# A change to a kernel

A Trainium2 kernel in raw Bass. Each change is traced through the code before it is run; then its result is given, and at the end why.

## The inputs

From the reference program:

~~~python
kernel_name = 'mk_early_fusion_embed_d1_tok_img512_r4_e080c5'
~~~

The reference program's inputs, by name, type and shape:

~~~text
x: float32 [16, 32, 32, 29]
x_txt: int32 [16, 77]
L0_tok_W: float32 [29, 128]
L0_txt_pos_table: float32 [512, 128]
L0_txt_nest_table: float32 [16, 128]
L0_txt_seg_table: float32 [8, 128]
L0_txt_W: float32 [384, 128]
L0_attn_kernel: float32 [24, 128, 64]
L0_attn_head_kernel: float32 [512, 128]
L0_ffn_ln_scale: float32 [128]
L0_ffn_ln_bias: float32 [128]
L0_ffn_shared_in_w: float32 [512, 128]
L0_ffn_shared_out_w: float32 [128, 256]
L0_ffn_shared_out_b: float32 [128]
L0_ffn_expert_in_w: float32 [512, 128]
L0_ffn_expert_out_weight: float32 [8, 128, 256]
L0_ffn_expert_out_bias: float32 [8, 128]
L0_ffn_group_gate_w: float32 [2, 128]
L0_ffn_expert_gate_w: float32 [8, 128]
L0_ffn_group_bias: float32 [2]
L0_ffn_expert_bias: float32 [8]
~~~

## The kernel

This version passes the check below. Parts that the changes do not touch are left out, as marked.

~~~python
from contextlib import ExitStack
import numpy as np
import concourse.bass as bass
from concourse import mybir
from concourse.alu_op_type import AluOpType as ALU
F32 = mybir.dt.float32
F32R = mybir.dt.float32r
I32 = mybir.dt.int32
ACT = mybir.ActivationFunctionType
AX = mybir.AxisListType
P = 128
B, HW, F = 16, 1024, 29
TXT = 77
T = HW + TXT
TP = T + 1
IMG = HW // P
NT = IMG + 1
TW = NT * P
D = 128
H, DH = 8, 64
PAIRS = H // 2
CHUNK = 368
CHUNKS = [(0, CHUNK), (CHUNK, CHUNK), (2 * CHUNK, TP - 2 * CHUNK)]
NC = len(CHUNKS)
STEPS = NC * NT
ALL = PAIRS * STEPS
GW = 3 * P
E, EG, HID = 8, 4, 256
KC = HID // P
HALF = H * DH // 2
EPS = 1e-5
NEST, SEG = 16, 8
LANES = 4
SB = 3
NP = 3
PROJ = [4 + j for j in range(NT)]
STATS, TURN, GATE, WEIGHTS = 13, 18, 22, 25
EMBED = 60
MAXROW = 23
STORE = 102
PAUSE = ("pause",)
DIV = 4
def rows(t):
    return P if t < IMG else TXT
def queries(j):
    return P if j < IMG else TP - IMG * P
LOAD = {"v": (48, 0, 36), "qk": (48, 95, 130), "max": (16, 50, 0), "maxrow": (10, 50, 0), "sum": (65, 0, 36),
        "proj": (88, 20, 0), "turn1": (30, 50, 50), "turn2": (30, 0, 50), "gate": (60, 180, 0),
        "count": (30, 0, 50), "up": (48, 60, 20), "upx": (48, 60, 36), "shared": (66, 20, 0),
        "expert": (135, 155, 0), "turnx": (20, 0, 40), "embed": (90, 70, 0)}
STEP = (130, 0, 70)
EVEN_MAX, EVEN_V, EVEN_POST = (0, 1, 0), (1, 0, 0), (1, 0.5, 0)
def projections(p):
    return [("qk", p, "kq"[n % 2], n // 2) for n in range(2 * NC)]
def maxima(p):
    units, first_need, seen = [], {}, set()
    for n in range(1, 2 * NC):
        c0, cw = CHUNKS[(n - 1) // 2]
        new = [("max", p, i, j, c) for i in range(2) for j in range(NT) for c in range(n // 2 + 1)
               if j * P + queries(j) <= c0 + cw and (i, j, c) not in seen]
        seen |= {u[2:] for u in new}
        first_need[new[0]] = projections(p)[0 if n == 1 else n:n + 1]
        units += new
    return units, first_need
def load(u):
    return LOAD["upx" if u[0] == "up" and u[2:] == (1, u[3], 1) else u[0]]
# ... lines 67 to 69 left out
    def put(s, u):
        at[s].append(u)
        used[s] = [a + b for a, b in zip(used[s], load(u))]
        if u[0] == "sum":
            for part in range(DIV + 1):
                used[s + 1 + part][1] += 63 if part < DIV else 45
        if load(u) == LOAD["upx"]:
            used[s + 2][1] += 50
    def fill(units, first, last, weights):
        def weighted(loads):
            return sum(w * x for w, x in zip(weights, loads))
# ... lines 81 to 148 left out
        self.before = before
# ... lines 150 to 159 left out
    def after(self, times):
        return [b + times * u for b, u in zip(self.before, self.uses)]
    def value(self, it, u):
        k = self.bank[u]
        return it * self.uses[k] + self.before[k] + self.order[u]
def fusion_kernel(nc, x, x_txt, tok_w, pos, nest, seg, txt_w, attn_w, head_w, ln_scale, ln_bias,
# ... lines 166 to 168 left out
    text_dram = nc.dram_tensor("text_rows", (B, TXT, D), F32, kind="Internal").ap()
    resid_dram = nc.dram_tensor("resid_rows", (B, P, NT * D), F32, kind="Internal").ap()
    def sb(stack, name, shape, dt=F32):
        return stack.enter_context(nc.sbuf_tensor(name, shape, dt))
    def sem(name):
        return ctx.enter_context(nc.semaphore(name))
    scores = ctx.enter_context(nc.psum_tensor("scores", [P, SB, 512], F32))
    o_ps = ctx.enter_context(nc.psum_tensor("o_ps", [P, 512], F32))
    work = ctx.enter_context(nc.psum_tensor("work", [P, LANES, 512], F32))
# ... lines 178 to 184 left out
    up_hi = sb(ctx, "up_hi", [P, 2, 4, P], F32R)
    up_lo = sb(ctx, "up_lo", [P, 2, 4, P], F32R)
    down_hi = sb(ctx, "down_hi", [P, KC, E * D], F32R)
    down_lo = sb(ctx, "down_lo", [P, KC, E * D], F32R)
    down_sh = sb(ctx, "down_sh", [P, KC, D])
    gate_w = sb(ctx, "gate_w", [P, 2 + E])
    gate_b = sb(ctx, "gate_b", [P, 2 + E])
# ... lines 192 to 197 left out
    s_pool = sem("s_pool")
    s_turned = sem("s_turned")
    s_taken = sem("s_taken")
    s_dve = sem("s_dve")
    s_hi = sem("s_hi")
    s_stored = sem("s_stored")
    s_chain = sem("s_chain")
    with ExitStack() as tmp:
        attn_raw = sb(tmp, "attn_raw", [P, 3 * H, DH])
        in_raw = sb(tmp, "in_raw", [P, 2, 4, D])
        out_raw = sb(tmp, "out_raw", [P, 1 + E, HID])
        gates_raw = sb(tmp, "gates_raw", [2 + E, D])
        pos_raw = sb(tmp, "pos_raw", [TXT, D])
        tab_raw = sb(tmp, "tab_raw", [NEST + SEG, D])
        txt_wr = sb(tmp, "txt_wr", [P, 3, D])
        turned = sb(tmp, "turned", [P, 4, 512])
        tabs_n = sb(tmp, "tabs_n", [P, NEST + SEG])
        tabs_s = sb(tmp, "tabs_s", [P, NEST + SEG])
        pos_t = sb(tmp, "pos_t", [P, TXT])
        base = sb(tmp, "base", [TXT, D])
        rows24 = sb(tmp, "rows24", [NEST + SEG, D])
        tok_i = sb(tmp, "tok_i", [B, TXT], I32)
        tok = sb(tmp, "tok", [B, TXT])
        opens = sb(tmp, "opens", [B, TXT])
        closes = sb(tmp, "closes", [B, TXT])
        one_b = sb(tmp, "one_b", [B, TXT])
        runs = sb(tmp, "runs", [B, TXT])
        low = sb(tmp, "low", [B, TXT])
        idx = sb(tmp, "idx", [B, 2, TXT])
        idx_t = sb(tmp, "idx_t", [TXT, 2, B])
        iota_e = sb(tmp, "iota_e", [TXT, NEST])
        onehot = sb(tmp, "onehot", [TXT, B, NEST + SEG])
        hot_t = sb(tmp, "hot_t", [NEST + SEG, B, TXT])
        text_h = sb(tmp, "text_h", [TXT, B, D])
        block = tmp.enter_context(nc.Block())
        N_ZEROED = 4
        @block.gpsimd
        def _(pool):
            nc.gpsimd.memset(ident[:], 0.0).then_inc(s_pool, 1)
            pool.wait_ge(s_pool, 1)
            nc.gpsimd.affine_select(out=ident[:], in_=ident[:], compare_op=ALU.not_equal, fill=1.0,
                                    base=0, pattern=[[-1, P]], channel_multiplier=1).then_inc(s_pool, 1)
            nc.gpsimd.iota(iota_e[:], pattern=[[1, NEST]], base=0, channel_multiplier=0,
                           allow_small_or_imprecise_dtypes=True).then_inc(s_pool, 1)
        @block.sync
        def _(sp):
            sp.dma_start(tok_i[:], x_txt).then_inc(loaded, 16)
            sp.dma_start(pos_raw[:], pos[0:TXT, :]).then_inc(raw_loaded, 16)
            sp.dma_start(tab_raw[0:NEST, :], nest).then_inc(raw_loaded, 16)
            sp.dma_start(tab_raw[NEST:NEST + SEG, :], seg).then_inc(raw_loaded, 16)
            sp.dma_start(txt_wr[:], txt_w.rearrange("(a p) n -> p a n", p=P)).then_inc(raw_loaded, 16)
            sp.dma_start(gates_raw[0:2, :], group_w).then_inc(raw_loaded, 16)
            sp.dma_start(gates_raw[2:2 + E, :], expert_w).then_inc(raw_loaded, 16)
            sp.dma_start(in_raw[:, 0], sh_in.rearrange("(a p) n -> p a n", p=P)).then_inc(raw_loaded, 16)
            sp.dma_start(in_raw[:, 1], ex_in.rearrange("(a p) n -> p a n", p=P)).then_inc(raw_loaded, 16)
            sp.dma_start(out_raw[:, 0], sh_out).then_inc(raw_loaded, 16)
            sp.dma_start(out_raw[:, 1:], ex_out.rearrange("e p n -> p e n")).then_inc(raw_loaded, 16)
            sp.dma_start(attn_raw[:], attn_w.rearrange("a p n -> p a n")).then_inc(raw_loaded, 16)
            sp.dma_start(wo[:], head_w.rearrange("(a p) n -> p a n", p=P)).then_inc(raw_loaded, 16)
            sp.dma_start(ln_cols[:, 0:1], ln_scale.rearrange("(p a) -> p a", a=1)).then_inc(raw_loaded, 16)
            sp.dma_start(ln_cols[:, 1:2], ln_bias.rearrange("(p a) -> p a", a=1)).then_inc(raw_loaded, 16)
            sp.dma_start(gate_b[:, 0:2], group_b.rearrange("(a n) -> a n", a=1).broadcast_to((P, 2))).then_inc(raw_loaded, 16)
            sp.dma_start(gate_b[:, 2:2 + E], expert_b.rearrange("(a n) -> a n", a=1).broadcast_to((P, E))).then_inc(raw_loaded, 16)
            sp.wait_ge(zeroed, N_ZEROED)
            for q in range(4):
                sp.dma_start(bias_rows[32 * q:32 * q + E, q, :], ex_out_b).then_inc(raw_loaded, 16)
                sp.dma_start(bias_rows[32 * q + E:32 * q + E + 1, q, :],
                             sh_out_b.rearrange("(a n) -> a n", a=1)).then_inc(raw_loaded, 16)
                sp.dma_start(tok_blocks[32 * q:32 * q + F, q, :], tok_w).then_inc(raw_loaded, 16)
            sp.wait_ge(s_taken, 11)
            sp.dma_start(text_dram.rearrange("b t d -> t b d"), text_h[:]).then_inc(s_stored, 16)
            sp.wait_ge(s_stored, 16)
            sp.wait_ge(raw_loaded, 16 * 28)
# ... lines 271 to 273 left out
        groups = [turns[n:n + 4] for n in range(0, len(turns), 4)]
        NG = len(groups)
        @block.tensor
        def _(pe):
            pe.wait_ge(raw_loaded, 16 * 28)
            pe.wait_ge(s_pool, 2)
            nc.tensor.transpose(work[:, 0, 0:2 + E], gates_raw[:], ident[0:2 + E, 0:2 + E])
            nc.tensor.transpose(work[:, 0, 16:16 + TXT], pos_raw[:], ident[0:TXT, 0:TXT])
            nc.tensor.transpose(work[:, 0, 128:128 + NEST + SEG], tab_raw[:],
                                ident[0:NEST + SEG, 0:NEST + SEG]).then_inc(s_turned, 1)
            pe.wait_ge(s_dve, 1)
            nc.tensor.transpose(work[0:TXT, 1, 0:B], idx[:, 0, :], ident[0:B, 0:B])
            nc.tensor.transpose(work[0:TXT, 1, B:2 * B], idx[:, 1, :], ident[0:B, 0:B]).then_inc(s_turned, 1)
            pe.wait_ge(s_taken, 1)
            nc.tensor.matmul(work[0:TXT, 2, 0:D], pos_t[:], txt_wr[:, 0, :], start=True, stop=True)
            nc.tensor.matmul(work[0:NEST + SEG, 2, D:2 * D], tabs_n[:], txt_wr[:, 1, :], start=True, stop=False)
            nc.tensor.matmul(work[0:NEST + SEG, 2, D:2 * D], tabs_s[:], txt_wr[:, 2, :],
                             start=False, stop=True).then_inc(s_turned, 1)
            pe.wait_ge(s_taken, 3)
            for g in range(4):
                for i in range(4):
                    last = nc.tensor.transpose(work[0:NEST + SEG, g, i * TXT:(i + 1) * TXT],
                                               onehot[:, 4 * g + i, :], ident[0:TXT, 0:TXT])
                last.then_inc(s_turned, 1)
            for g in range(4):
                pe.wait_ge(s_taken, 4 + g)
                for i in range(4):
                    last = nc.tensor.matmul(work[0:TXT, g, i * D:(i + 1) * D],
                                            hot_t[:, 4 * g + i, :], rows24[:], start=True, stop=True)
                last.then_inc(s_turned, 1)
            for g, group in enumerate(groups):
                pe.wait_ge(s_taken, 8 + g)
                for i, (src, _) in enumerate(group):
                    last = nc.tensor.transpose(work[:, g % LANES, i * P:(i + 1) * P], src, ident[:])
                last.then_inc(s_turned, 1)
        @block.scalar
        def _(act):
            act.wait_ge(raw_loaded, 16 * 28)
            v = attn_raw[:].rearrange("p (h w) n -> p w h n", w=3)
            nc.scalar.copy(wqk_hi[:, 0], v[:, 0])
            nc.scalar.copy(wqk_hi[:, 1], v[:, 1])
            nc.scalar.copy(wv_hi[:].rearrange("p (h n) -> p h n", h=H), v[:, 2]).then_inc(s_hi, 1)
        @block.vector
        def _(dve):
            nc.vector.memset(bias_rows[:], 0.0).then_inc(zeroed, 1)
            nc.vector.memset(tok_blocks[:], 0.0).then_inc(zeroed, 1)
            nc.vector.memset(ones[:], 1.0).then_inc(zeroed, 1)
            nc.vector.memset(one_b[:], 1.0).then_inc(zeroed, 1)
            done = [0]
            chain = s_chain
            def then(ins):
                done[0] += 1
                ins.then_inc(chain, 1)
                dve.wait_ge(chain, done[0])
            dve.wait_ge(loaded, 16)
            dve.wait_ge(zeroed, N_ZEROED)
            then(nc.vector.tensor_copy(tok[:], tok_i[:]))
            for mark, codes in ((opens, (40.0, 123.0, 91.0)), (closes, (41.0, 125.0, 93.0))):
                then(nc.vector.tensor_scalar(mark[:], tok[:], codes[0], None, ALU.is_equal))
                for code in codes[1:]:
                    then(nc.vector.scalar_tensor_tensor(out=mark[:], in0=tok[:], scalar=code, in1=mark[:],
                                                        op0=ALU.is_equal, op1=ALU.add))
            then(nc.vector.tensor_tensor(opens[:], opens[:], closes[:], ALU.subtract))
            then(nc.vector.tensor_tensor_scan(runs[:], one_b[:], opens[:], 0.0, ALU.mult, ALU.add))
            then(nc.vector.tensor_tensor_scan(low[:], runs[:], runs[:], 0.0, ALU.min, ALU.min))
            then(nc.vector.tensor_tensor(opens[:], runs[:], low[:], ALU.subtract))
            then(nc.vector.tensor_scalar(idx[:, 0, :], opens[:], 0.0, float(NEST - 1), ALU.max, ALU.min))
            then(nc.vector.tensor_scalar(closes[:], tok[:], 39990.0, None, ALU.is_gt))
# ... lines 342 to 346 left out
            nc.vector.tensor_copy(idx[:, 1, :], low[:]).then_inc(s_dve, 1)
            dve.wait_ge(s_turned, 1)
            nc.vector.tensor_copy(gate_w[:], work[:, 0, 0:2 + E])
            nc.vector.tensor_copy(pos_t[:], work[:, 0, 16:16 + TXT])
            nc.vector.memset(tabs_n[:, NEST:], 0.0)
            nc.vector.memset(tabs_s[:, 0:NEST], 0.0)
            nc.vector.tensor_copy(tabs_n[:, 0:NEST], work[:, 0, 128:128 + NEST])
            nc.vector.tensor_copy(tabs_s[:, NEST:], work[:, 0, 128 + NEST:128 + NEST + SEG]).then_inc(s_taken, 1)
            dve.wait_ge(s_turned, 2)
            then(nc.vector.tensor_copy(idx_t[:].rearrange("p a b -> p (a b)"), work[0:TXT, 1, 0:2 * B]))
            dve.wait_ge(s_pool, 3)
            for w, (a, n) in enumerate(((0, NEST), (NEST, SEG))):
                last = nc.vector.tensor_tensor(onehot[:, :, a:a + n],
                                               idx_t[:, w, :].unsqueeze(2).broadcast_to((TXT, B, n)),
                                               iota_e[:, 0:n].unsqueeze(1).broadcast_to((TXT, B, n)), ALU.is_equal)
            last.then_inc(s_taken, 1)
            dve.wait_ge(s_turned, 3)
            then(nc.vector.tensor_copy(base[:], work[0:TXT, 2, 0:D]))
            nc.vector.tensor_copy(rows24[:], work[0:NEST + SEG, 2, D:2 * D]).then_inc(s_taken, 1)
            for g in range(4):
                dve.wait_ge(s_turned, 4 + g)
                nc.vector.tensor_copy(hot_t[:, 4 * g:4 * g + 4, :].rearrange("p a b -> p (a b)"),
                                      work[0:NEST + SEG, g, 0:4 * TXT]).then_inc(s_taken, 1)
            for g in range(4):
                dve.wait_ge(s_turned, 8 + g)
                nc.vector.tensor_tensor(text_h[:, 4 * g:4 * g + 4, :],
                                        work[0:TXT, g, :].rearrange("p (a b) -> p a b", a=4),
                                        base[:].unsqueeze(1).broadcast_to((TXT, 4, D)), ALU.add).then_inc(s_taken, 1)
            for g, group in enumerate(groups):
                dve.wait_ge(s_turned, 12 + g)
                n = len(group) * P
                then(nc.vector.tensor_copy(turned[:, g % 4, 0:n], work[:, g % LANES, 0:n]))
                if g < 2:
                    then(nc.vector.tensor_copy(up_hi[:, g].rearrange("p a n -> p (a n)"), turned[:, g % 4, :]))
                    nc.vector.tensor_tensor(up_lo[:, g].rearrange("p a n -> p (a n)"), turned[:, g % 4, :],
                                            up_hi[:, g].rearrange("p a n -> p (a n)"), ALU.subtract).then_inc(s_taken, 1)
                    continue
                for i in range(len(group)):
                    m = 4 * (g - 2) + i
                    e, k = m // KC, m % KC
                    src = turned[:, g % 4, i * P:(i + 1) * P]
                    if e == 0:
                        ins = nc.vector.tensor_copy(down_sh[:, k, :], src)
                    else:
                        hi, lo = down_hi[:, k, (e - 1) * D:e * D], down_lo[:, k, (e - 1) * D:e * D]
                        then(nc.vector.tensor_copy(hi, src))
                        ins = nc.vector.tensor_tensor(lo, src, hi, ALU.subtract)
                    if i < len(group) - 1:
                        then(ins)
                ins.then_inc(s_taken, 1)
            dve.wait_ge(s_hi, 1)
            v = attn_raw[:].rearrange("p (h w) n -> p w h n", w=3)
            nc.vector.tensor_tensor(wqk_lo[:, 0], v[:, 0], wqk_hi[:, 0], ALU.subtract)
            nc.vector.tensor_tensor(wqk_lo[:, 1], v[:, 1], wqk_hi[:, 1], ALU.subtract)
            nc.vector.tensor_tensor(wv_lo[:].rearrange("p (h n) -> p h n", h=H), v[:, 2],
                                    wv_hi[:].rearrange("p (h n) -> p h n", h=H), ALU.subtract)
    yt_hi = sb(ctx, "yt_hi", [P, TW], F32R)
    yt_lo = sb(ctx, "yt_lo", [P, TW], F32R)
    q_a = [[sb(ctx, f"q_a{r}{i}", [P, TP], F32R) for i in range(2)] for r in range(2)]
    k_a = [[sb(ctx, f"k_a{r}{i}", [P, TP], F32R) for i in range(2)] for r in range(2)]
    q_b = [[sb(ctx, f"q_b{r}{i}", [P, TP], F32R) for i in range(2)] for r in range(2)]
    k_b = [[sb(ctx, f"k_b{r}{i}", [P, TP], F32R) for i in range(2)] for r in range(2)]
    values = sb(ctx, "values", [P, NT, H * DH])
    probs = sb(ctx, "probs", [P, NP, 2, CHUNK])
    sums = sb(ctx, "sums", [P, 2, 2, CHUNK])
    heads_t = sb(ctx, "heads_t", [P, PAIRS, TW])
    part_max = sb(ctx, "part_max", [P, 2 * NT, NC])
    neg_max = sb(ctx, "neg_max", [P, 2 * NT])
    max_rows = sb(ctx, "max_rows", [2 * NT, P], F32R)
    h_in = sb(ctx, "h_in", [P, NT, D])
    h_out = sb(ctx, "h_out", [P, NT, D])
    normed = sb(ctx, "normed", [P, NT * D])
    x_t = normed[:, 0:2 * P]
    counts = sb(ctx, "counts", [P, 12, 32])
    counts_t = sb(ctx, "counts_t", [P, 3 * P])
    flat_hi = sb(ctx, "flat_hi", [P, GW], F32R)
# ... lines 423 to 443 left out
    four = sb(ctx, "four", [P, EG])
# ... lines 445 to 460 left out
    qk_hi = sem("qk_hi")
    max_ready = sem("max_ready")
    yt_hi_ready = sem("yt_hi_ready")
    var_ready = [sem(f"var_ready{n}") for n in range(2)]
    rstd_ready = [sem(f"rstd_ready{n}") for n in range(2)]
    shift_ready = [sem(f"shift_ready{n}") for n in range(2)]
    norm_ready = [sem(f"norm_ready{n}") for n in range(2)]
    flat_split = sem("flat_split")
    sel_ready = sem("sel_ready")
    sel_exp = sem("sel_exp")
    counted = sem("counted")
    tanh_ready = sem("tanh_ready")
    hid_hi_ready = sem("hid_hi_ready")
    hid_split = sem("hid_split")
    sp_passed = sem("sp_passed")
    prepared = sem("prepared")
    last_max = [maxima(p)[0][-1] for p in range(PAIRS)]
    max_needs = {}
    for p in range(PAIRS):
        max_needs.update(maxima(p)[1])
    pro = Segment(False, False, True, [0] * LANES)
    first = Segment(True, False, True, pro.after(1))
    loop = Segment(True, True, True, first.after(1))
    last = Segment(True, True, False, loop.after(B - 2))
    epi = Segment(False, True, False, last.after(1))
    def wait(eng, s, v):
        if not isinstance(v, int) or v > 0:
            eng.wait_ge(s, v)
    def wait_filled(eng, seg, it, u):
        wait(eng, filled[seg.bank[u]], seg.value(it, u))
    def wait_drained(eng, seg, it, *units):
        for k in range(LANES):
            of_bank = [u for u in units if seg.bank[u] == k]
            if of_bank:
                wait(eng, drained[k], seg.value(it, max(of_bank, key=seg.order.get)))
    def wait_bank(eng, seg, it, u, *needed):
        wait(eng, drained[seg.bank[u]], seg.value(it, u) - 1)
        wait_drained(eng, seg, it, *[n for n in needed if seg.bank[n] != seg.bank[u]])
    def run(eng, step):
        def iteration(seg, it, b):
            for s in range(ALL):
                step(seg, it, b, s)
        iteration(pro, 0, -1)
        iteration(first, 0, 0)
        with eng.Fori(1, B - 1) as b:
            iteration(loop, b - 1, b)
        iteration(last, 0, B - 1)
        iteration(epi, 0, B)
    def cut(s):
        return s // STEPS, s % STEPS // NT, s % NT
    def summed(s):
        return (NT - 1) * (s // NT) + max(s % NT, 1)
    block = ctx.enter_context(nc.Block())
    @block.tensor
    def _(pe):
        def needs(u):
            if u in (("v", 0, 0), ("qk", 0, "k", 0)):
                return [("turn1", g) for g in range(3)]
            if u[0] == "max":
                return max_needs.get(u, [])
            if u[0] == "gate":
                return [("turn2", g) for g in range(3)]
            if u[0] == "shared":
                return [("up", u[1] // 3, 0, k, 1) for k in range(KC)] + [("count",)]
            if u[0] == "embed":
                return [("turnx",)]
            return []
        def unit(seg, it, b, u):
            k, kind = seg.bank[u], u[0]
            w = work[:, k, :]
            wait_bank(pe, seg, it, u, *needs(u))
            if kind == "v":
                _, half, j = u
# ... lines 534 to 550 left out
            elif kind == "maxrow":
                pe.wait_ge(max_ready, PAIRS * b + (u[1] - 1) % PAIRS + 2)
                mm = nc.tensor.transpose(w[0:2 * NT, 0:P], neg_max[:], ident[:])
            elif kind == "sum":
                q = u[1]
                bb = b - 1 if q == PAIRS * NC - 1 else b
                pe.wait_ge(sums_done, (NT - 1) * (PAIRS * NC * bb + q + 1))
                cw = CHUNKS[q % NC][1]
                for i in range(2):
                    mm = nc.tensor.matmul(w[64 * i:64 * i + 64, 0:cw], ones[:], sums[:, q % 2, i, 0:cw],
                                          start=True, stop=True)
            elif kind == "proj":
                j = u[1]
                if j == 0:
                    pe.wait_ge(heads_scaled, PAIRS * NC * b - 1)
                if (j + 1) * P > CHUNKS[-1][0] and j * P <= CHUNKS[-1][0]:
                    pe.wait_ge(heads_scaled, PAIRS * NC * b)
                for p in range(PAIRS):
                    mm = nc.tensor.matmul(w[:, 0:D], heads_t[:, p, j * P:(j + 1) * P], wo[:, p, :],
                                          start=(p == 0), stop=(p == PAIRS - 1))
            elif kind in ("turn1", "turn2"):
                g, n = u[1], int(kind == "turn2")
                item = b - 1 if n else b + 1
                pe.wait_ge(norm_ready[n], NT * item + 3 * g + 3)
                for j in range(3):
                    mm = nc.tensor.transpose(w[:, j * P:(j + 1) * P],
# ... lines 577 to 581 left out
            elif kind == "count":
                pe.wait_ge(counted, b)
                for g in range(3):
                    mm = nc.tensor.transpose(w[:, g * P:(g + 1) * P],
                                             counts[:, 4 * g:4 * g + 4, :].rearrange("p a n -> p (a n)"), ident[:])
            elif kind == "up":
                _, c, path, k2, half = u
                pe.wait_ge(flat_split, 3 * (b - 1) + c + 1)
                m = 2 * half + k2
                for n, (wt, y) in enumerate(((up_hi, flat_hi), (up_hi, flat_lo), (up_lo, flat_hi))):
# ... lines 592 to 600 left out
            elif kind == "expert":
                _, t, g = u
                pe.wait_ge(hid_split, 3 * KC * (b - 1) + KC * (t // 3 + 1))
                cols = slice(t % 3 * P, (t % 3 + 1) * P)
                ops = [(k2, h, wt) for k2 in range(KC)
# ... lines 606 to 609 left out
            elif kind == "turnx":
                pe.wait_ge(x_loaded, 16 * (b + 2))
                if seg.post:
                    pe.wait_ge(flat_split, 3 * b)
                for g in range(2):
                    mm = nc.tensor.transpose(w[:, g * P:(g + 1) * P],
# ... lines 616 to 621 left out
        def score(seg, b, s):
            p, c, t = cut(s)
            if s % STEPS == 0:
                pe.wait_ge(max_loaded, 64 * (PAIRS * b + p + 1))
            c0, cw = CHUNKS[c]
            n = rows(t)
            for i in range(2):
                h = 2 * s + i
                wait(pe, probs_ready, 2 * ALL * b + h - SB + 1)
                o = scores[0:n, h % SB, 0:cw]
                nc.tensor.matmul(o, k_a[p % 2][i][:, t * P:t * P + n], q_a[p % 2][i][:, c0:c0 + cw],
# ... lines 633 to 635 left out
        def weigh(seg, it, b, s):
            p, c, t = cut(s)
            pe.wait_ge(probs_ready, 2 * (ALL * b + s + 1))
            if s == 0:
                for k in range(LANES):
                    wait(pe, drained[k], it * seg.uses[k] + seg.before[k])
            if s == ALL // 2:
                wait_drained(pe, seg, it, *[("v", 1, j) for j in range(NT)])
            if t == 0:
                wait(pe, heads_out, PAIRS * NC * b + s // NT)
            cw, n = CHUNKS[c][1], rows(t)
            for i in range(2):
                h = 2 * p + i
                mm = nc.tensor.matmul(o_ps[64 * i:64 * i + 64, 0:cw], values[0:n, t, h * DH:(h + 1) * DH],
                                      probs[0:n, s % NP, i, 0:cw], start=(t == 0), stop=(t == NT - 1))
            mm.then_inc(probs_used, 1)
        def step(seg, it, b, s):
            units = seg.at[s]
            if seg.attn:
                score(seg, b, s)
            if s == 0 and seg.ends:
                weigh(seg, it, b - 1, ALL - 1)
            if seg.attn and s > 0:
                early = len(units) // 2 if s % NT else 0
                for u in units[:early]:
                    unit(seg, it, b, u)
                units = units[early:]
                weigh(seg, it, b, s - 1)
            for u in units:
                unit(seg, it, b, u)
        pe.wait_ge(prepared, 1)
        run(pe, step)
    @block.scalar
    def _(act):
        def unit(seg, it, b, u):
            k, kind = seg.bank[u], u[0]
            w = work[:, k, :]
            if kind not in ("v", "qk", "sum", "turn1", "turn2", "count", "up", "turnx") or (kind == "up" and u[4]):
                return
            wait_filled(act, seg, it, u)
            if kind == "v":
                _, half, j = u
                wait(act, probs_used, ALL * b if half else ALL * b + ALL // 2)
                nc.scalar.copy(values[:, j, half * HALF:(half + 1) * HALF], w[:, 0:HALF]).then_inc(drained[k], 1)
            elif kind == "qk":
                _, p, what, c = u
                c0, cw = CHUNKS[c]
                for i in range(2):
                    src = w[64 * i:64 * i + 64, 0:cw]
                    a, z = (k_a, k_a) if what == "k" else (q_a, q_b)
                    nc.scalar.copy(a[p % 2][i][0:64, c0:c0 + cw], src)
                    o = 64 if what == "k" else 0
                    nc.scalar.copy(z[p % 2][i][o:o + 64, c0:c0 + cw], src).then_inc(qk_hi, 1)
            elif kind == "sum":
                q = u[1]
                cw = CHUNKS[q % NC][1]
                nc.scalar.copy(sums[:, q % 2, 0, 0:cw], w[:, 0:cw]).then_inc(drained[k], 1)
            elif kind == "turn1":
                g = u[1]
                nc.scalar.copy(yt_hi[:, g * GW:(g + 1) * GW], w[:, 0:GW]).then_inc(yt_hi_ready, 1)
            elif kind == "turn2":
                g = u[1]
                nc.scalar.activation(normed[:, g * GW:(g + 1) * GW], w[:, 0:GW], ACT.Identity,
                                     bias=ln_cols[:, 1:2], scale=ln_cols[:, 0:1]).then_inc(drained[k], 1)
            elif kind == "count":
                nc.scalar.copy(counts_t[:], w[:, 0:3 * P]).then_inc(drained[k], 1)
            elif kind == "turnx":
                nc.scalar.copy(x_t, w[:, 0:2 * P]).then_inc(drained[k], 1)
            elif kind == "up":
                _, c, path, k2, half = u
                nc.scalar.activation(hid[:, path, k2, :], w[:, 0:GW], ACT.Tanh, scale=0.5).then_inc(tanh_ready, 1)
        def normalise(n, item, src, g):
            act.wait_ge(shift_ready[n], item + 1)
            for j in range(3 * g, 3 * g + 3):
                nc.scalar.activation(normed[:, j * D:(j + 1) * D], src[:, j, :], ACT.Identity,
                                     bias=shift[n][:, j:j + 1], scale=rstd[n][:, j:j + 1]).then_inc(norm_ready[n], 1)
        def heads(seg, it, b, q):
            act.wait_ge(probs_used, ALL * b + NT * (q + 1))
            if q < NC and seg.post:
                wait_filled(act, seg, it, ("proj", 3 * q + 2))
            c0, cw = CHUNKS[q % NC]
            nc.scalar.copy(heads_t[:, q // NC, c0:c0 + cw], o_ps[:, 0:cw]).then_inc(heads_out, 1)
        def step(seg, it, b, s):
            if seg.attn:
                p, c, t = cut(s)
                wait(act, probs_used, ALL * b + s - NP + 1)
                if not isinstance(b, int) or b > 0 or s >= NP:
                    wait(act, sums_done, (NT - 1) * PAIRS * NC * b + summed(s - NP))
                cw, n = CHUNKS[c][1], rows(t)
                for i in range(2):
                    h = 2 * s + i
                    act.wait_ge(scores_ready, 2 * ALL * b + h + 1)
                    nc.scalar.activation(probs[0:n, s % NP, i, 0:cw], scores[0:n, h % SB, 0:cw], ACT.Exp,
                                         scale=DH ** -0.5).then_inc(probs_ready, 1)
                if t == 0 and s > 0:
                    heads(seg, it, b, s // NT - 1)
            if s == 0 and seg.ends:
                heads(seg, it, b - 1, PAIRS * NC - 1)
            if seg.post and s == GATE + 2:
                act.wait_ge(sel_ready, b)
                nc.scalar.activation(e_exp[:], e_sel[:], ACT.Exp).then_inc(sel_exp, 1)
            for u in seg.at[s]:
                unit(seg, it, b, u)
            if seg.post and TURN - 2 <= s <= TURN:
                normalise(1, b - 1, h_out, s - TURN + 2)
            if seg.prep and EMBED + 8 <= s <= EMBED + 10:
                normalise(0, b + 1, h_in, s - EMBED - 8)
            for u in seg.at[s - 1] if s > 0 else []:
                if load(u) == LOAD["upx"]:
                    wait_drained(act, seg, it, u)
                    nc.scalar.copy(hid_hi[:, u[3], :], hid[:, 1, u[3], :]).then_inc(hid_hi_ready, 1)
        act.wait_ge(prepared, 1)
        run(act, step)
    @block.vector
    def _(dve):
        done = [0]
        inverted = {}
        def then(ins):
            done[0] += 1
            ins.then_inc(s_chain, 1)
            dve.wait_ge(s_chain, done[0])
        def unit(seg, it, b, u):
            k, kind = seg.bank[u], u[0]
            w = work[:, k, :]
            if kind in ("v", "sum", "turn2", "count", "turnx"):
                return
            wait_filled(dve, seg, it, u)
            if kind == "qk":
# ... lines 764 to 766 left out
                for i in range(2):
                    dve.wait_ge(qk_hi, n + i + 1)
                    src = w[64 * i:64 * i + 64, 0:cw]
                    if what == "k":
                        ins = nc.vector.tensor_tensor(k_b[p % 2][i][0:64, c0:c0 + cw], src,
                                                      k_a[p % 2][i][0:64, c0:c0 + cw], ALU.subtract)
                    else:
                        ins = nc.vector.tensor_tensor(q_a[p % 2][i][64:128, c0:c0 + cw], src,
                                                      q_b[p % 2][i][0:64, c0:c0 + cw], ALU.subtract)
                ins.then_inc(drained[k], 1)
            elif kind == "max":
                _, p, i, j, c = u
# ... lines 779 to 792 left out
            elif kind == "turn1":
                g = u[1]
                dve.wait_ge(yt_hi_ready, 3 * (b + 1) + g + 1)
                cols = slice(g * GW, (g + 1) * GW)
                nc.vector.tensor_tensor(yt_lo[:, cols], w[:, 0:GW], yt_hi[:, cols], ALU.subtract).then_inc(drained[k], 1)
            elif kind == "gate":
                nc.vector.tensor_tensor(logits[:], w[:, 0:NT * (2 + E)].rearrange("p (a n) -> p a n", a=NT),
# ... lines 800 to 819 left out
            elif kind == "expert":
                _, t, g = u
                wait_drained(dve, seg, it, ("expert", t, 0) if g else ("shared", t))
                o = h_out[:, t, :]
                for e in range(EG):
# ... lines 825 to 827 left out
                    if e < EG - 1:
                        then(ins)
                ins.then_inc(drained[k], 1)
            elif kind == "embed":
                g = u[1]
# ... lines 833 to 835 left out
        def divide(seg, it, b, q, part):
# ... lines 837 to 841 left out
            if part < DIV:
                cols = slice(part * CHUNK // DIV, min((part + 1) * CHUNK // DIV, cw))
                done[0] += 1
                nc.vector.reciprocal(inverse[:, cols], inverse[:, cols]).then_inc(s_chain, 1)
                inverted[q] = done[0]
            else:
# ... lines 848 to 851 left out
        def split_flat(seg, it, c):
            wait_drained(dve, seg, it, ("turn2", c))
            src = normed[:, c * GW:(c + 1) * GW]
            then(nc.vector.tensor_copy(flat_hi[:], src))
            nc.vector.tensor_tensor(flat_lo[:], src, flat_hi[:], ALU.subtract).then_inc(flat_split, 1)
        def statistics(src, tiles):
            for j in tiles:
                ins = nc.vector.bn_stats(stats[:, j, :], src[:, j, :])
            return ins
        def moments(n):
            nc.vector.tensor_tensor(mean2[:], stats[:, :, 1], stats[:, :, 4], ALU.add)
            nc.vector.tensor_tensor(msq[:], stats[:, :, 2], stats[:, :, 5], ALU.add)
            then(nc.vector.tensor_tensor(mdiff[:], stats[:, :, 1], stats[:, :, 4], ALU.subtract))
            nc.vector.tensor_scalar(neg_mean[n][:], mean2[:], -0.5, None, ALU.mult)
            then(nc.vector.scalar_tensor_tensor(out=mdiff[:], in0=mdiff[:], scalar=0.25, in1=mdiff[:],
                                                op0=ALU.mult, op1=ALU.mult))
            ins = nc.vector.scalar_tensor_tensor(out=var[n][:], in0=msq[:], scalar=1.0 / D, in1=mdiff[:],
                                                 op0=ALU.mult, op1=ALU.add)
            then(ins)
            scale, eps = (1.0 + EPS, EPS * EPS) if n else (1.0, EPS)
            nc.vector.tensor_scalar(var[n][:], var[n][:], scale, eps, ALU.mult, ALU.add).then_inc(var_ready[n], 1)
        def choose_group():
            nc.vector.tensor_tensor(g_on[:, 0, :], logits[:, :, 0], logits[:, :, 1], ALU.is_ge)
            then(nc.vector.tensor_tensor(g_on[:, 1, :], logits[:, :, 1], logits[:, :, 0], ALU.is_gt))
            for g, o in ((0, e_tmp), (1, e_sel)):
                ins = nc.vector.tensor_tensor(o[:], logits[:, :, 2 + g * EG:2 + (g + 1) * EG],
                                              g_on[:, g, :].unsqueeze(2).broadcast_to((P, NT, EG)), ALU.mult)
            then(ins)
            then(nc.vector.tensor_tensor(e_sel[:], e_sel[:], e_tmp[:], ALU.add))
            then(nc.vector.tensor_reduce(e_max[:], e_sel[:], AX.X, ALU.max))
        def rank_experts():
            for d in (1, 2, 3):
                nc.vector.tensor_tensor(beats[:, d - 1, :, 0:EG - d], e_sel[:, :, d:], e_sel[:, :, 0:EG - d], ALU.is_gt)
            then(nc.vector.tensor_copy(rank[:], four[:].unsqueeze(1).broadcast_to((P, NT, EG))))
            nc.vector.tensor_tensor(e_sel[:], e_sel[:], e_max[:].unsqueeze(2).broadcast_to((P, NT, EG)),
                                    ALU.subtract).then_inc(sel_ready, 1)
            for d in (1, 2, 3):
                m = beats[:, d - 1, :, 0:EG - d]
                then(nc.vector.tensor_tensor(rank[:, :, 0:EG - d], rank[:, :, 0:EG - d], m, ALU.add))
                then(nc.vector.tensor_tensor(rank[:, :, d:], rank[:, :, d:], m, ALU.subtract))
            then(nc.vector.tensor_scalar(rank[:], rank[:], 1.5, None, ALU.is_lt))
        def weights(b):
            for g in range(2):
                nc.vector.tensor_tensor(counts[:, 0:NT, g * EG:(g + 1) * EG], rank[:],
                                        g_on[:, g, :].unsqueeze(2).broadcast_to((P, NT, EG)), ALU.mult)
            nc.vector.memset(counts[:, 0:NT, E:E + 1], 1.0).then_inc(counted, 1)
            dve.wait_ge(sel_exp, b)
            nc.vector.tensor_tensor(e_tmp[:], e_exp[:], rank[:], ALU.mult)
# ... lines 900 to 910 left out
        def step(seg, it, b, s):
# ... lines 912 to 915 left out
            for u in seg.at[s - 2] if s > 1 else []:
                if load(u) == LOAD["upx"]:
                    _, c, _, k2, _ = u
                    dve.wait_ge(hid_hi_ready, 3 * KC * (b - 1) + KC * c + k2 + 1)
                    nc.vector.tensor_tensor(hid_lo[:, k2, :], hid[:, 1, k2, :], hid_hi[:, k2, :],
                                            ALU.subtract).then_inc(hid_split, 1)
            for u in seg.at[s]:
                unit(seg, it, b, u)
# ... lines 924 to 933 left out
                    moments(1)
                if s == TURN + 3:
                    split_flat(seg, it, 0)
                if s == GATE + 1:
                    rank_experts()
                if s == WEIGHTS:
                    weights(b)
            if seg.prep:
                for g in range(2):
                    if s == EMBED + 2 + g:
                        wait_drained(dve, seg, it, ("embed", g))
                        then(statistics(h_in, range(4 * g, 4 * g + 4 + g)))
                if s == EMBED + 4:
                    moments(0)
        nc.vector.sem_clear(s_chain)
        for r in range(2):
            for i in range(2):
                nc.vector.memset(q_b[r][i][64:128, :].bitcast(F32), 0.0)
                then(nc.vector.memset(k_b[r][i][64:128, :].bitcast(F32), 0.0))
                nc.vector.memset(k_b[r][i][64:65, :].bitcast(F32), 1.0)
        nc.vector.memset(heads_t[:], 0.0)
        nc.vector.memset(part_max[:], 0.0)
        nc.vector.memset(h_in[:], 0.0)
        nc.vector.memset(minus_half[:], -0.5)
        nc.vector.memset(four[:, 0:1], 0.0)
        nc.vector.memset(four[:, 1:2], 1.0)
        nc.vector.memset(four[:, 2:3], 2.0)
        nc.vector.memset(four[:, 3:4], 3.0)
        nc.vector.memset(counts[:], 0.0).then_inc(prepared, 1)
        dve.wait_ge(prepared, 1)
        run(dve, step)
    @block.gpsimd
    def _(pool):
        def root(n, item):
            pool.wait_ge(var_ready[n], item + 1)
            nc.gpsimd.tensor_tensor(rstd[n][:], var[n][:], minus_half[:], ALU.pow).then_inc(rstd_ready[n], 1)
            pool.wait_ge(rstd_ready[n], item + 1)
            nc.gpsimd.tensor_tensor(shift[n][:], neg_mean[n][:], rstd[n][:], ALU.mult).then_inc(shift_ready[n], 1)
        def step(seg, it, b, s):
            if seg.post and s == STATS:
                root(1, b - 1)
            if seg.prep and s == EMBED + 4:
                root(0, b + 1)
            if not seg.attn:
                return
            p, c, t = cut(s)
            if t == 0:
                return
            q = s // NT
            cw, n = CHUNKS[c][1], rows(t)
            pool.wait_ge(probs_ready, 2 * (ALL * b + s + 1))
            acc = sums[0:n, q % 2, :, 0:cw]
            if t == 1:
                if not isinstance(b, int) or b > 0 or q >= 2:
                    pool.wait_ge(heads_scaled, PAIRS * NC * b + q - 1)
                nc.gpsimd.tensor_tensor(acc, probs[:, (s - 1) % NP, :, 0:cw], probs[:, s % NP, :, 0:cw],
                                        ALU.add).then_inc(sums_done, 1)
            else:
                pool.wait_ge(sums_done, (NT - 1) * (PAIRS * NC * b + q) + t - 1)
                nc.gpsimd.tensor_tensor(acc, acc, probs[0:n, s % NP, :, 0:cw], ALU.add).then_inc(sums_done, 1)
        pool.wait_ge(prepared, 1)
        run(pool, step)
    @block.sync
    def _(sp):
        def wait_then(sem_wait, *args):
            sem_wait(*args)
            sp.sem_inc(sp_passed, 1)
        x_rows = x.rearrange("b h w f -> b (h w) f").rearrange("b (p j) f -> b p j f", j=IMG)
        out_img = out[:, 0:HW, :].rearrange("b (p j) d -> b p j d", j=IMG)
        def seed(n):
            sp.dma_start(h_in[:, 0:IMG, :], pe_table.rearrange("(p j) d -> p j d", j=IMG)).then_inc(seeded, 16)
            sp.dma_start(h_in[0:TXT, IMG, :], text_dram[n]).then_inc(seeded, 16)
        def step(seg, it, b, s):
            if seg.post and s == 0:
                wait_then(sp.wait_ge, resid_stored, 16 * b)
                sp.dma_start(h_out[:].rearrange("p a n -> p (a n)"), resid_dram[b - 1]).then_inc(resid_loaded, 16)
            if seg.prep and s == 30:
                if seg.post:
                    wait_then(wait_drained, sp, seg, it, ("count",))
                sp.dma_start(counts[:, 0:IMG, 0:F], x_rows[b + 1]).then_inc(x_loaded, 16)
                wait_then(wait, sp, norm_ready[0], NT * (b + 1))
                seed(b + 1)
            if seg.prep and s == EMBED + 3:
                wait_then(wait_drained, sp, seg, it, ("embed", 1))
                sp.dma_start(resid_dram[b + 1], h_in[:].rearrange("p a n -> p (a n)")).then_inc(resid_stored, 16)
                wait_then(sp.wait_ge, resid_stored, 16 * (b + 2))
            for u in seg.at[s]:
                if u[0] == "maxrow":
                    wait_then(wait_drained, sp, seg, it, u)
                    for i in range(2):
                        row = q_b[u[1] % 2][i][64:65, :].bitcast(F32)
                        r = i * NT
                        sp.dma_start(row[:, 0:HW].rearrange("p (a n) -> p a n", a=IMG),
                                     max_rows[r:r + IMG, :].bitcast(F32)).then_inc(max_loaded, 16)
                        sp.dma_start(row[:, HW:TP], max_rows[r + IMG:r + NT, 0:TP - HW].bitcast(F32)).then_inc(max_loaded, 16)
            if seg.post and s == STORE:
                wait_then(wait_drained, sp, seg, it, ("expert", NT - 1, 1))
                sp.dma_start(out_img[b - 1], h_out[:, 0:IMG, :]).then_inc(out_stored, 16)
                sp.dma_start(out[b - 1, HW:T, :], h_out[0:TXT, IMG, :]).then_inc(out_stored, 16)
                wait_then(sp.wait_ge, out_stored, 32 * b)
        sp.wait_ge(prepared, 1)
        run(sp, step)
    ctx.close()
_INS = ['x', 'x_txt', 'L0_tok_W', 'L0_txt_pos_table', 'L0_txt_nest_table', 'L0_txt_seg_table', 'L0_txt_W',
        'L0_attn_kernel', 'L0_attn_head_kernel', 'L0_ffn_ln_scale', 'L0_ffn_ln_bias', 'L0_ffn_shared_in_w',
        'L0_ffn_shared_out_w', 'L0_ffn_shared_out_b', 'L0_ffn_expert_in_w', 'L0_ffn_expert_out_weight',
        'L0_ffn_expert_out_bias', 'L0_ffn_group_gate_w', 'L0_ffn_expert_gate_w', 'L0_ffn_group_bias',
        'L0_ffn_expert_bias']
def position_table():
    position = np.arange(HW, dtype=np.float32)[:, None]
    div_term = np.exp(np.arange(0, D, 2, dtype=np.float32) * np.float32(-np.log(10000.0) / D))
    table = np.zeros((HW, D), dtype=np.float32)
    table[:, 0::2] = np.sin(position * div_term)
    table[:, 1::2] = np.cos(position * div_term)
    return table
def kernel(**inputs):
# ... lines 1050 to 1053 left out
    for name in _INS + ["pe_table"]:
        a = np.ascontiguousarray(inputs[name] if name in inputs else position_table())
        arrays[f"in_{name}_dram"] = a
        args.append(nc.dram_tensor(f"in_{name}_dram", a.shape, mybir.dt.from_np(a.dtype), kind="ExternalInput").ap())
    args.append(nc.dram_tensor("out_0_dram", (B, T, D), F32, kind="ExternalOutput").ap())
# ... lines 1059 to 1062 left out
~~~

## The check

Each version is built for the chip and then run in the instruction-level simulator with its race detector on. The run must end, and the outputs must be finite and agree with the reference within bounds. A version can fail by a data race, a semaphore race, a deadlock, NaN or inf, wrong values, a read of memory that it has not written, or a refusal by the build. The simulator fills memory that was never written with NaN and refuses most reads of bytes that still belong to an earlier tile. The race detector takes semaphore waits and drains, with what follows from them, as order. Queue order serves between TensorE's matmuls and transposes, except in the row-tile case below; on another engine it does not order a compute instruction's write after an earlier compute instruction's read, whatever the distance. It also counts as data races, when nothing orders them, two engines on one PSUM bank and 32-partition quadrant, reads included; two matmuls from different row tiles of one tiling mode into one bank and quadrant; and two Pool instructions in which different Q7 cores both read or both write the same 16 partitions, the cores being counted from each operand's start partition. A wait on an engine's compute instruction covers its earlier compute instructions. Most reads of SBUF or PSUM bytes last written under another tensor's name are refused, padding included.

## Change 1, to the kernel above

~~~diff
--- before.py
+++ after.py
@@ -35,7 +35,7 @@
 NP = 3
 PROJ = [4 + j for j in range(NT)]
 STATS, TURN, GATE, WEIGHTS = 13, 18, 22, 25
-EMBED = 60
+EMBED = 59
 MAXROW = 23
 STORE = 102
 PAUSE = ("pause",)
@@ -210,7 +210,6 @@
         pos_raw = sb(tmp, "pos_raw", [TXT, D])
         tab_raw = sb(tmp, "tab_raw", [NEST + SEG, D])
         txt_wr = sb(tmp, "txt_wr", [P, 3, D])
-        turned = sb(tmp, "turned", [P, 4, 512])
         tabs_n = sb(tmp, "tabs_n", [P, NEST + SEG])
         tabs_s = sb(tmp, "tabs_s", [P, NEST + SEG])
         pos_t = sb(tmp, "pos_t", [P, TXT])
@@ -313,6 +312,18 @@
             nc.scalar.copy(wqk_hi[:, 0], v[:, 0])
             nc.scalar.copy(wqk_hi[:, 1], v[:, 1])
             nc.scalar.copy(wv_hi[:].rearrange("p (h n) -> p h n", h=H), v[:, 2]).then_inc(s_hi, 1)
+            for g, group in enumerate(groups):
+                act.wait_ge(s_turned, 12 + g)
+                w = work[:, g % LANES, :]
+                if g < 2:
+                    nc.scalar.copy(up_hi[:, g].rearrange("p a n -> p (a n)"), w).then_inc(s_hi, 1)
+                    continue
+                for i in range(len(group)):
+                    m = 4 * (g - 2) + i
+                    e, k = m // KC, m % KC
+                    dst = down_sh[:, k, :] if e == 0 else down_hi[:, k, (e - 1) * D:e * D]
+                    ins = nc.scalar.copy(dst, w[:, i * P:(i + 1) * P])
+                ins.then_inc(s_hi, 1)
         @block.vector
         def _(dve):
             nc.vector.memset(bias_rows[:], 0.0).then_inc(zeroed, 1)
@@ -373,28 +384,20 @@
                                         work[0:TXT, g, :].rearrange("p (a b) -> p a b", a=4),
                                         base[:].unsqueeze(1).broadcast_to((TXT, 4, D)), ALU.add).then_inc(s_taken, 1)
             for g, group in enumerate(groups):
-                dve.wait_ge(s_turned, 12 + g)
-                n = len(group) * P
-                then(nc.vector.tensor_copy(turned[:, g % 4, 0:n], work[:, g % LANES, 0:n]))
+                dve.wait_ge(s_hi, 2 + g)
+                w = work[:, g % LANES, :]
                 if g < 2:
-                    then(nc.vector.tensor_copy(up_hi[:, g].rearrange("p a n -> p (a n)"), turned[:, g % 4, :]))
-                    nc.vector.tensor_tensor(up_lo[:, g].rearrange("p a n -> p (a n)"), turned[:, g % 4, :],
+                    nc.vector.tensor_tensor(up_lo[:, g].rearrange("p a n -> p (a n)"), w,
                                             up_hi[:, g].rearrange("p a n -> p (a n)"), ALU.subtract).then_inc(s_taken, 1)
                     continue
                 for i in range(len(group)):
                     m = 4 * (g - 2) + i
                     e, k = m // KC, m % KC
-                    src = turned[:, g % 4, i * P:(i + 1) * P]
-                    if e == 0:
-                        ins = nc.vector.tensor_copy(down_sh[:, k, :], src)
-                    else:
-                        hi, lo = down_hi[:, k, (e - 1) * D:e * D], down_lo[:, k, (e - 1) * D:e * D]
-                        then(nc.vector.tensor_copy(hi, src))
-                        ins = nc.vector.tensor_tensor(lo, src, hi, ALU.subtract)
-                    if i < len(group) - 1:
-                        then(ins)
+                    if e > 0:
+                        cols = slice((e - 1) * D, e * D)
+                        ins = nc.vector.tensor_tensor(down_lo[:, k, cols], w[:, i * P:(i + 1) * P],
+                                                      down_hi[:, k, cols], ALU.subtract)
                 ins.then_inc(s_taken, 1)
-            dve.wait_ge(s_hi, 1)
             v = attn_raw[:].rearrange("p (h w) n -> p w h n", w=3)
             nc.vector.tensor_tensor(wqk_lo[:, 0], v[:, 0], wqk_hi[:, 0], ALU.subtract)
             nc.vector.tensor_tensor(wqk_lo[:, 1], v[:, 1], wqk_hi[:, 1], ALU.subtract)
@@ -473,7 +476,9 @@
     hid_hi_ready = sem("hid_hi_ready")
     hid_split = sem("hid_split")
     sp_passed = sem("sp_passed")
+    cleared = sem("cleared")
     prepared = sem("prepared")
+    PREPARED = 2
     last_max = [maxima(p)[0][-1] for p in range(PAIRS)]
     max_needs = {}
     for p in range(PAIRS):
@@ -663,7 +668,7 @@
                 weigh(seg, it, b, s - 1)
             for u in units:
                 unit(seg, it, b, u)
-        pe.wait_ge(prepared, 1)
+        pe.wait_ge(prepared, PREPARED)
         run(pe, step)
     @block.scalar
     def _(act):
@@ -744,7 +749,7 @@
                 if load(u) == LOAD["upx"]:
                     wait_drained(act, seg, it, u)
                     nc.scalar.copy(hid_hi[:, u[3], :], hid[:, 1, u[3], :]).then_inc(hid_hi_ready, 1)
-        act.wait_ge(prepared, 1)
+        act.wait_ge(prepared, PREPARED)
         run(act, step)
     @block.vector
     def _(dve):
@@ -946,21 +951,20 @@
                 if s == EMBED + 4:
                     moments(0)
         nc.vector.sem_clear(s_chain)
+        nc.vector.memset(counts[:], 0.0)
+        nc.vector.memset(h_in[:, IMG, :], 0.0).then_inc(cleared, 1)
         for r in range(2):
             for i in range(2):
-                nc.vector.memset(q_b[r][i][64:128, :].bitcast(F32), 0.0)
                 then(nc.vector.memset(k_b[r][i][64:128, :].bitcast(F32), 0.0))
                 nc.vector.memset(k_b[r][i][64:65, :].bitcast(F32), 1.0)
-        nc.vector.memset(heads_t[:], 0.0)
+        nc.vector.memset(heads_t[:, :, TP:], 0.0)
         nc.vector.memset(part_max[:], 0.0)
-        nc.vector.memset(h_in[:], 0.0)
         nc.vector.memset(minus_half[:], -0.5)
         nc.vector.memset(four[:, 0:1], 0.0)
         nc.vector.memset(four[:, 1:2], 1.0)
         nc.vector.memset(four[:, 2:3], 2.0)
-        nc.vector.memset(four[:, 3:4], 3.0)
-        nc.vector.memset(counts[:], 0.0).then_inc(prepared, 1)
-        dve.wait_ge(prepared, 1)
+        nc.vector.memset(four[:, 3:4], 3.0).then_inc(prepared, 1)
+        dve.wait_ge(prepared, PREPARED)
         run(dve, step)
     @block.gpsimd
     def _(pool):
@@ -991,7 +995,11 @@
             else:
                 pool.wait_ge(sums_done, (NT - 1) * (PAIRS * NC * b + q) + t - 1)
                 nc.gpsimd.tensor_tensor(acc, acc, probs[0:n, s % NP, :, 0:cw], ALU.add).then_inc(sums_done, 1)
-        pool.wait_ge(prepared, 1)
+        for r in range(2):
+            for i in range(2):
+                ins = nc.gpsimd.memset(q_b[r][i][64:128, :].bitcast(F32), 0.0)
+        ins.then_inc(prepared, 1)
+        pool.wait_ge(prepared, PREPARED)
         run(pool, step)
     @block.sync
     def _(sp):
@@ -1031,7 +1039,7 @@
                 sp.dma_start(out_img[b - 1], h_out[:, 0:IMG, :]).then_inc(out_stored, 16)
                 sp.dma_start(out[b - 1, HW:T, :], h_out[0:TXT, IMG, :]).then_inc(out_stored, 16)
                 wait_then(sp.wait_ge, out_stored, 32 * b)
-        sp.wait_ge(prepared, 1)
+        wait_then(sp.wait_ge, cleared, 1)
         run(sp, step)
     ctx.close()
 _INS = ['x', 'x_txt', 'L0_tok_W', 'L0_txt_pos_table', 'L0_txt_nest_table', 'L0_txt_seg_table', 'L0_txt_W',
~~~

### Trace

1. The diff, in order.
 - `EMBED` goes from 60 to 59.
 - `turned` leaves the temporary SBUF stack.
 - ScalarE gains a loop over `groups`. It reads `work[:, g % LANES, :]`, writes `up_hi`, `down_sh` and `down_hi`, waits on `s_turned` and increments `s_hi`.
 - VectorE's loop waits on `s_hi`, reads the same bank and writes only `up_lo` and `down_lo`. Its `then` calls and `dve.wait_ge(s_hi, 1)` go.
 - Semaphore `cleared` and constant `PREPARED = 2` are added. TensorE, ScalarE, VectorE and Pool wait for 2, while SP waits for `cleared` at 1.
 - The `counts` memset moves first. The `h_in` memset shrinks to tile `IMG`, and the `heads_t` memset to columns `TP:`.
 - The `q_b` memsets move to Pool, whose last one increments `prepared`.

2. Group sizes. `up` supplies two groups of four, since ScalarE and VectorE treat `g < 2` as the up weights. The rest is (1+E)·KC = 18 blocks, which gives 4, 4, 4, 4, 2 if lines 271 to 273 build them as the consuming indices imply. Those lines are left out. Seven groups use banks 0,1,2,3,0,1,2.

3. Does `s_turned` at `12 + g` still mean group g? TensorE's increments are one for the tables, one for `idx` and one for the base matmuls. Four follow for `onehot` and four for the text rows, making 11. Group 0 brings 12 and group 6 brings 18, so ScalarE's wait names the right transposes.

4. Does `s_hi` name the right copy? The `wv_hi` copy makes it 1. Group 0 makes 2, group 3 makes 5 and group 6 makes 8. VectorE waits for `2 + g`, and ScalarE is the only incrementer. Only the last copy of a group increments, but the check states that a wait on an engine's compute instruction covers its earlier compute instructions. The removed wait for 1 is implied by the wait for 8, so `wqk_hi` and `wv_hi` are complete before the final subtractions. `attn_raw` is ordered through ScalarE's `raw_loaded` wait.

5. Can two engines meet in one bank?
 - ScalarE finishes bank g before VectorE starts it, through `s_hi`. While VectorE subtracts group 0 in bank 0, ScalarE is at most on other banks. To touch bank 0 again it needs group 4's transposes.
 - TensorE writes group 4 after `s_taken` reaches 12. The count is 3 after `rows24`, 7 after `hot_t`, 11 after `text_h` and 12 after group 0's subtraction, which itself followed ScalarE's read.
 - At the seam with `text_h`, group 0 needs 8, which is the read of bank 0. Group 3 needs 11, the read of bank 3. ScalarE on bank 0 beside VectorE's text read of bank 1 touches different banks.
 - Group 6 in bank 2 needs 14, which is group 2 taken.
 The PSUM page of the Trainium skill makes any two engines on one bank and quadrant a collision, reads included. The waits above exclude every such pair.

6. Are values and increments preserved? In group 2, m is 0 to 3, so e is 0,0,1,1. ScalarE writes `down_sh` twice and `down_hi` twice; VectorE assigns `ins` at i=2 and i=3, so `ins.then_inc(s_taken, 1)` lands on this group's last subtraction. Group 6 has m = 16, 17, e = 8, columns 896 to 1023, inside E·D = 1024. Each low part is PSUM minus the rounded high part actually stored, so the pair still sums to the source. A VectorE operation with one PSUM input and one SBUF input is legal, and ScalarE may read PSUM. For `g < 2`, all 512 columns of `w` were written by four transposes.

7. Does `s_chain` survive the removed `then` calls? `done` is a Python count, so it shrinks with the increments. The last remaining one is the `base` copy, whose wait follows at once. `nc.vector.sem_clear(s_chain)` comes in the next block, again on VectorE. Four `k_b` `then` calls follow it, as four did before.

8. Is `prepared` at 2 reachable, and unambiguous? VectorE contributes one at `four[:, 3:4]`, and Pool one after the fourth `q_b` memset. Both contribute before their own waits, so there is no cycle. A value of 2 requires both. VectorE's earlier memsets of `part_max`, `heads_t` and `minus_half` are covered.

9. SP now starts early; which bytes does it touch? In `pro`, step 30 loads `counts[:, 0:IMG, 0:F]` and seeds `h_in`. The `cleared` increment sits on the `h_in` memset, and the `counts` memset precedes it on VectorE, so both are finished. The wait on `norm_ready[0]` has value 0 and is skipped. The next SP action waits for `embed` to drain. The row DMA into `q_b` partition 64 must follow Pool's zeroing: it waits for `maxrow` drained, a unit that ScalarE returns from, so VectorE drains it after its `prepared` wait. That closes the write-after-write. The added `sem_inc(sp_passed, 1)` has no printed waiter.

10. Which bytes lost their zeroing, and who writes them under that name now?
 - `h_in[:, 0:IMG, :]` is written whole, on 128 partitions, by the position-table DMA. Tile `IMG` is zeroed on all partitions and then rows 0 to 76 are seeded.
 - `heads_t` columns 0 to 1101 come from `heads`: chunks 0–367, 368–735 and 736–1101, all 128 partitions of `o_ps`, for each of four pairs. Columns 1102 to 1151 are zeroed. `proj` reads up to 1151 only after `heads_scaled`, so every byte is written.
 - `q_b[64:128]` is zeroed by Pool before TensorE passes 2. Rows 0:64 come from ScalarE.
 The four Pool memsets go to four distinct tensors, so no partition range is written twice, and memset on SBUF is a Pool operation. Space falls by 8 KiB per partition in the temporary phase.

11. `EMBED` at 59. Steps shift together: statistics at 61 and 62, the residual store at 62, moments and `root` at 63, `normalise` at 67 to 69. VectorE computes `moments(0)` before Pool's wait on `var_ready`, and `normalise` waits on `shift_ready`. Could `turnx`, which waits for `flat_split` at 3·b, be pulled ahead of VectorE's third split and stall it? The placement of `turnx` and the later splits lies in the left-out planner and step lines, so no printed line settles this. The printed consumers are guarded by waits, so a shift could only stall, not race.

12. Weighing. No printed fault was found. The riskiest new access is ScalarE and VectorE both reading the transposed bank while TensorE refills it. `dve.wait_ge(s_hi, 2 + g)`, with TensorE's `pe.wait_ge(s_taken, 8 + g)`, closes it. SP's early start is closed by `cleared`. What remains is the unseen schedule around `EMBED`. The forecast is a pass.

Verdict before the run: it passes the check (chance of passing: 82 in 100).

### Result

The version passed the check.

## Why change 1 passed

A near version failed with a semaphore race:

~~~text
SemaphoreRace: SP (I-17156) waits for semaphore $149 prepared >= 1, which can be met by Pool (I-15652) (incremented it to 1) and also by DVE (I-11802) (incremented it to 2): on hardware the wait may pass after either.
~~~

From that version to this one:

~~~diff
--- before.py
+++ after.py
@@ -477,6 +477,7 @@
     hid_split = sem("hid_split")
     sp_passed = sem("sp_passed")
+    cleared = sem("cleared")
     prepared = sem("prepared")
-    PREPARED = 3
+    PREPARED = 2
     last_max = [maxima(p)[0][-1] for p in range(PAIRS)]
     max_needs = {}
@@ -952,5 +953,5 @@
         nc.vector.sem_clear(s_chain)
         nc.vector.memset(counts[:], 0.0)
-        nc.vector.memset(h_in[:, IMG, :], 0.0).then_inc(prepared, 1)
+        nc.vector.memset(h_in[:, IMG, :], 0.0).then_inc(cleared, 1)
         for r in range(2):
             for i in range(2):
@@ -1039,5 +1040,5 @@
                 sp.dma_start(out[b - 1, HW:T, :], h_out[0:TXT, IMG, :]).then_inc(out_stored, 16)
                 wait_then(sp.wait_ge, out_stored, 32 * b)
-        wait_then(sp.wait_ge, prepared, 1)
+        wait_then(sp.wait_ge, cleared, 1)
         run(sp, step)
     ctx.close()
~~~

The break point is SP's early start. SP now skips the full `prepared` wait and in the prologue loads `counts[:, 0:IMG, 0:F]` and seeds `h_in`; VectorE must first have zeroed `counts` and tile `IMG` of `h_in`. `nc.vector.memset(h_in[:, IMG, :], 0.0).then_inc(cleared, 1)` and `wait_then(sp.wait_ge, cleared, 1)` keep this right: `cleared` has one printed incrementer. The earlier `counts` memset is on VectorE too, and the check says that a wait on an engine's compute instruction covers its earlier compute instructions.

The near version put that increment on `prepared`, with `PREPARED = 3`, and SP waited for `prepared` at 1. Pool also increments `prepared` after its `q_b` memsets. The message shows Pool making it 1 and DVE making it 2, so Pool alone could release SP. The DVE instruction I-11802 is likely the `h_in` memset. SP could then load `counts` or `h_in` before VectorE zeroes them; that harm was not run.

The deciding rule is the message's: a wait must not be meetable by different increments. With `PREPARED = 2`, one increment from VectorE and one from Pool, a wait for 2 needs both. The kernel before the change had one incrementer of `prepared`, so waiting for 1 was sound there.

In the setup, `s_turned` at `12 + g`, `s_hi` at `2 + g` and `s_taken` at `8 + g` keep ScalarE, VectorE and TensorE apart on each bank.

On a chip. No chip run of this version is shown, and a pass in the simulator leaves that open.

The trace in hindsight. Steps 8 and 9 decided it: `prepared` at 2 requires both engines, and `cleared` orders SP after the two memsets. The near version's message bears out exactly that point, though step 12 ranked the shared bank as riskier.

Step 10 is false in "so no partition range is written twice": the four Pool memsets all write partitions 64 to 127, in four different tensors. They are safe because every operand starts at partition 64, so the same Q7 core serves the same partitions each time.

Step 2's group list, step 9's claim that VectorE drains `maxrow`, and step 11's schedule rest on left-out lines; step 11's "could only stall, not race" is a guess. The pass settles the `turnx` doubt for the simulator.

To carry over. When a start-up semaphore gains a second incrementing engine, check that every wait on it needs all the increments; a wait for fewer, as for one engine's early memsets, must not be meetable by different increments, as it is not with a semaphore of its own or where every increment that it does not count is ordered after the wait or after the increments that it counts.
